# A change to a kernel

A Trainium2 kernel in raw Bass. Each change is traced through the code before it is run; then its result is given, and at the end why.

## The inputs

From the reference program:

~~~python
kernel_name = 'mk_audio_tower_d2_tok_audfeat768_r4_24239d'
~~~

The reference program's inputs, by name, type and shape:

~~~text
x: float32 [4, 64, 750]
L0_tok_w_t3: float32 [1, 4, 3]
L0_tok_b_t3: float32 [1]
L0_tok_w_c3: float32 [1, 4, 3]
L0_tok_b_c3: float32 [1]
L0_tok_w_t5: float32 [1, 4, 5]
L0_tok_b_t5: float32 [1]
L0_tok_w_c5: float32 [1, 4, 5]
L0_tok_b_c5: float32 [1]
L0_tok_w_t7: float32 [1, 4, 7]
L0_tok_b_t7: float32 [1]
L0_tok_w_c7: float32 [1, 4, 7]
L0_tok_b_c7: float32 [1]
L0_attn_Wq: float32 [192, 192]
L0_attn_Wk: float32 [192, 192]
L0_attn_Wv: float32 [192, 192]
L0_attn_Wo: float32 [192, 192]
L0_ffn_norm_w: float32 [192]
L0_ffn_router_w: float32 [8, 192]
L0_ffn_gate_w: float32 [8, 384, 192]
L0_ffn_up_w: float32 [8, 384, 192]
L0_ffn_down_w: float32 [8, 192, 384]
L1_attn_wq: float32 [192, 768]
L1_attn_wk: float32 [192, 768]
L1_attn_wv: float32 [192, 768]
L1_attn_wproj: float32 [768, 192]
L1_attn_bproj: float32 [192]
L1_attn_rk_v: float32 [30, 64]
L1_attn_rk_h: float32 [30, 64]
L1_attn_rv_v: float32 [30, 64]
L1_attn_rv_h: float32 [30, 64]
L1_ffn_Ws: float32 [192, 8]
L1_ffn_bs: float32 [8]
L1_ffn_W1: float32 [8, 192, 768]
L1_ffn_b1: float32 [8, 768]
L1_ffn_W2: float32 [8, 768, 192]
L1_ffn_b2: float32 [8, 192]
~~~

## The kernel

This version passes the check below. Parts that the changes do not touch are left out, as marked.

~~~python
import itertools
import numpy as np
import concourse.bass as bass
from concourse import mybir
from contextlib import ExitStack
F32 = mybir.dt.float32
F32R = mybir.dt.float32r
I32 = mybir.dt.int32
U32 = mybir.dt.uint32
ALU = mybir.AluOpType
ACT = mybir.ActivationFunctionType
AX = mybir.AxisListType
B, D, L = 4, 64, 750
# ... lines 14 to 19 left out
HALF = L // 2
# ... lines 21 to 57 left out
def conv_weights(w, b):
    out = np.zeros((17, 7, 4, 3), w[0].dtype)
    for k, width in enumerate(KS):
        at = 3 - width // 2
        for i in range(B):
            out[4 * i:4 * i + 4, at:at + width, i, k] = w[k][0]
        out[16, 3, :, k] = b[k][0]
    return out.reshape(17, 7, 12)
class Chain:
    def __init__(self, eng, sem):
        self.eng, self.sem, self.n = eng, sem, 0
    def __call__(self, ins):
        self.n += 1
        ins.then_inc(self.sem, 1)
        self.eng.wait_ge(self.sem, self.n)
# ... lines 73 to 85 left out
def token_mixer_and_attention(nc, keep, A, h, ident):
    ctx = ExitStack()
    with ctx:
        def sb(name, shape, dt=F32):
            return ctx.enter_context(nc.sbuf_tensor(name, shape, dt))
        def sem(name):
            return keep.enter_context(nc.semaphore(name))
# ... lines 93 to 129 left out
        S = sb("S", [128, L])
# ... lines 131 to 148 left out
        s_x, s_w, s_cst = sem("s_x"), sem("s_w"), sem("s_cst")
        s_id = sem("s_id")
        s_a, s_v, s_g = sem("s_a"), sem("s_v"), sem("s_g")
        s_xt, s_xtc = sem("s_xt"), sem("s_xtc")
        s_mean, s_var = sem("s_mean"), sem("s_var")
        s_std, s_sd = sem("s_std"), sem("s_sd")
        s_stat, s_statT, s_pool = sem("s_stat"), sem("s_statT"), sem("s_pool")
        s_conv, s_wgt, s_rows, s_rowc = sem("s_conv"), sem("s_wgt"), sem("s_rows"), sem("s_rowc")
        s_bm, s_usq, s_v0, s_phi, s_phiT, s_phic, s_S = (sem(n) for n in (
            "s_bm", "s_usq", "s_v0", "s_phi", "s_phiT", "s_phic", "s_S"))
        s_basis, s_qk, s_Mx, s_xy = (sem(n) for n in ("s_basis", "s_qk", "s_Mx", "s_xy"))
        s_vps, s_T3, s_C, s_Cc = sem("s_vps"), sem("s_T3"), sem("s_C"), sem("s_Cc")
        s_G, s_Gc, s_F = sem("s_G"), sem("s_Gc"), sem("s_F")
        s_u0, s_u0c = sem("s_u0"), sem("s_u0c")
        s_y, s_yn, s_yt, s_ytc, s_o, s_h = (sem(n) for n in ("s_y", "s_yn", "s_yt", "s_ytc", "s_o", "s_h"))
# ... lines 164 to 205 left out
        def _(pe):
# ... lines 207 to 235 left out
            for b in range(B):
                for c in range(CH):
                    at = 3 * (b * CH + c)
                    last = nc.tensor.matmul(ps[1][0:P, at:at + 3], xd[:, b, c * P:(c + 1) * P],
# ... lines 240 to 289 left out
            for b in range(B):
# ... lines 291 to 293 left out
                for f in range(2):
                    for n in range(2):
                        last = nc.tensor.matmul(ps[2 * f + n][0:NF, 0:HALF], sel[:, b, f, :],
                                                (phiT if f == 0 else S)[:, n * HALF:(n + 1) * HALF],
# ... lines 298 to 328 left out
        def _(act):
            link = Chain(act, s_a)
            for g in range(3):
                act.wait_ge(s_xt, g + 1)
                nc.scalar.activation(xT[:].rearrange("p c b d -> p (c b d)")[:, g * 512:(g + 1) * 512],
                                     ps[g][0:P, :], ACT.Copy).then_inc(s_xtc, 1)
# ... lines 335 to 344 left out
            nc.scalar.activation(poolT[:, 3:3 + 4 * P], ps[3][0:17, 0:4 * P], ACT.Copy)
            nc.scalar.activation(poolT[:, 3 + 4 * P:3 + L], ps[4][0:17, 0:2 * P], ACT.Copy)
            nc.scalar.activation(poolC[:, 3:3 + D], ps[5][0:17, 0:D], ACT.Copy).then_inc(s_pool, 1)
# ... lines 348 to 353 left out
            nc.scalar.activation(phiT[:, 0:4 * P], ps[0][:, 0:4 * P], ACT.Copy)
            nc.scalar.activation(phiT[:, 4 * P:L], ps[1][:, 0:2 * P], ACT.Copy).then_inc(s_phic, 1)
            act.wait_ge(s_u0, 1)
            nc.scalar.activation(u0row[:, 0:2, :].rearrange("p b e -> p (b e)"), ps[6][0:P, 0:2 * E], ACT.Copy)
            nc.scalar.activation(u0row[:, 2:4, :].rearrange("p b e -> p (b e)"), ps[7][0:P, 0:2 * E],
                                 ACT.Copy).then_inc(s_u0c, 1)
            for b in range(B):
                act.wait_ge(s_C, b + 1)
                nc.scalar.activation(C[:, b, :], ps[7][0:NF, 0:E + H0], ACT.Copy).then_inc(s_Cc, 1)
            for b in range(B):
# ... lines 364 to 366 left out
                for n in range(2):
                    last = nc.scalar.activation(G1[:, n * HALF:(n + 1) * HALF], ps[n][0:NF, 0:HALF], ACT.Copy)
                last.then_inc(s_Gc, 1)
            for t in range(NT):
# ... lines 371 to 373 left out
                nc.scalar.activation(yT[:, t % 2, :, :].rearrange("f k p -> f (k p)"), ps[6 + t % 2][0:96, 0:2 * P],
                                     ACT.Copy).then_inc(s_ytc, 1)
        @block.vector
        def _(dve):
# ... lines 378 to 398 left out
            v.sem_inc(s_stat, 1)
# ... lines 400 to 408 left out
            for k in range(3):
                rows, slot = (slice(0, D), slice(D, 2 * D))[k % 2], k // 2
# ... lines 411 to 436 left out
            link(v.reciprocal(rs[:], rs[:]))
# ... lines 438 to 451 left out
            v.sem_inc(s_phi, 1)
# ... lines 453 to 457 left out
            v.sem_inc(s_Mx, 1)
# ... lines 459 to 475 left out
            for b in range(B):
                dve.wait_ge(s_Gc, b + 1)
                for n in range(2):
                    at = slice(n * HALF, (n + 1) * HALF)
                    last = v.tensor_tensor(Ft[:, b, at], G1[:, at], ps[2 + n][0:NF, 0:HALF], ALU.mult)
# ... lines 481 to 487 left out
            for t in range(NT):
# ... lines 489 to 491 left out
                link(v.reciprocal(rden[:, t % 2, :], ps[t % 2][0:P, E:E + H0]))
# ... lines 493 to 500 left out
NE, SLOT = 8, 128
# ... lines 502 to 505 left out
ROW_PARTS = (slice(0, 112), slice(112, P))
class Moe:
    def __init__(self, name, top, width, gated):
# ... lines 509 to 511 left out
        self.rest = self.tiles - RING * self.turns
        assert 2 <= self.rest
# ... lines 514 to 517 left out
def moe(nc, keep, A, h, ident, cfg, out):
    name, top, S, turns, rest = cfg.name, cfg.top, cfg.tiles, cfg.turns, cfg.rest
    ctx = ExitStack()
    with ctx:
        def sb(n, shape, dt=F32):
            return ctx.enter_context(nc.sbuf_tensor(f"{name}_{n}", shape, dt))
        def sem(n):
            return keep.enter_context(nc.semaphore(f"{name}_{n}"))
# ... lines 526 to 537 left out
        at = sb("at", [P, top, NT], BF16)
# ... lines 539 to 556 left out
        pr = sb("pr", [P, NT, NE])
# ... lines 558 to 593 left out
        s_w, s_r, s_z, s_X, s_cst = sem("w"), sem("r"), sem("z"), sem("X"), sem("cst")
        s_v, s_ln, s_sd, s_n, s_xn = sem("v"), sem("ln"), sem("sd"), sem("n"), sem("xn")
        s_rt, s_rc, s_lg, s_ls, s_ex, s_m, s_rank, s_pos = (sem(k) for k in (
            "rt", "rc", "lg", "ls", "ex", "m", "rank", "pos"))
        s_eid, s_num, s_b, s_who = sem("eid"), sem("num"), sem("b"), sem("who")
        s_col, s_turn = sem("col"), sem("turn")
        s_in = [sem(f"in{j}") for j in range(RING)]
        s_st = [sem(f"st{j}") for j in range(RING)]
        s_xt, s_xc, s_gu, s_sg, s_h, s_ht, s_hc, s_c, s_y = (sem(k) for k in (
            "xt", "xc", "gu", "sg", "h", "ht", "hc", "c", "y"))
        s_got, s_out, s_res = [sem(f"got{b}") for b in range(B)], sem("out"), sem("res")
        block = ctx.enter_context(nc.Block())
        @block.sync
        def _(sp):
            sp.dma_start(wr[:], A[f"{name}_wr"]).then_inc(s_r, 16)
            sp.dma_start(row[:], A[f"{name}_row"].partition_broadcast(P)).then_inc(s_r, 16)
# ... lines 610 to 621 left out
            for j in range(RING):
                sp.wait_ge(s_st[j], 16 * (turns + 1 + (j < rest)))
# ... lines 624 to 631 left out
            if out is not None:
# ... lines 633 to 639 left out
        def _(pool):
# ... lines 641 to 688 left out
            with pool.Fori(0, turns) as i:
                for j in range(RING):
# ... lines 691 to 695 left out
                    pool.sem_inc(s_turn, 1)
                    gather(j)
                    pool.wait_ge(s_y, RING * i + (j + 2))
                    pool.sem_inc(s_turn, 1)
                    scatter(j)
            for j in range(rest):
                pool.wait_ge(s_st[j], 16 * (turns + 1))
            pool.tensor_copy(rows[:, 0:rest, 1], give[:, RING * turns:S]).then_inc(s_col, 1)
            pool.wait_ge(s_col, 2 * RING * turns + 2)
            for j in range(rest):
                pool.wait_ge(s_y, RING * turns + j + 2)
                scatter(j)
            for j in range(RING):
                pool.wait_ge(s_in[j], 16 * (turns + 1))
                pool.wait_ge(s_st[j], 16 * (turns + 1 + (j < rest)))
        @block.tensor
        def _(pe):
# ... lines 713 to 767 left out
            pe.sem_inc(s_ht, 1)
            pe.sem_inc(s_c, 1)
# ... lines 770 to 772 left out
            def turn(i, count, ahead):
# ... lines 774 to 800 left out
            with pe.Fori(0, turns) as i:
                turn(i, RING, RING)
            turn(turns, rest, rest - 2)
        @block.scalar
        def _(act):
# ... lines 806 to 810 left out
            for t in range(NT):
# ... lines 812 to 814 left out
                nc.scalar.activation(xnT[:, t % RING, :, :].rearrange("d k p -> d (k p)"),
                                     psG[t % 2][0:96, t // 2 % 2, 0:2 * P], ACT.Copy).then_inc(s_rc, 1)
            act.wait_ge(s_ls, 1)
            nc.scalar.activation(lg[:], lg[:], ACT.Exp).then_inc(s_ex, 1)
            def columns(buf):
                nc.scalar.activation(xgT[0:96, buf, :, :].rearrange("d k p -> d (k p)"), psX[0:96, 0:2 * SLOT],
                                     ACT.Copy).then_inc(s_xc, 1)
            if not cfg.gated:
                act.wait_ge(s_z, 2)
            for j in range(2):
                act.wait_ge(s_xt, j + 1)
                columns(j)
            def turn(i, count, ahead):
                for j in range(count):
# ... lines 829 to 836 left out
                    if j < ahead:
                        act.wait_ge(s_xt, RING * i + (j + 3))
                        columns(j % 2)
            with act.Fori(0, turns) as i:
                turn(i, RING, RING)
            turn(turns, rest, rest - 2)
        @block.vector
        def _(dve):
# ... lines 845 to 856 left out
            link(v.reciprocal(rstd[:], rstd[:]))
# ... lines 858 to 861 left out
            if cfg.gated:
                dve.wait_ge(s_sd, 2)
                link(v.reciprocal(msq[:], msq[:]))
# ... lines 865 to 884 left out
            link(v.reciprocal(lm[:], lm[:]))
            link(v.tensor_tensor(pr[:], lg[:], lm[:].unsqueeze(2).broadcast_to([P, NT, NE]), ALU.mult))
            dve.wait_ge(s_z, 2)
            for k in range(top):
                link(v.tensor_reduce(pe_[:, k, :], pr[:], AX.X, ALU.max))
                link(v.tensor_tensor(tmp[:], pr[:], pe_[:, k, :].unsqueeze(2).broadcast_to([P, NT, NE]), ALU.is_equal))
# ... lines 891 to 896 left out
                if k + 1 < top:
                    link(v.scalar_tensor_tensor(pr[:].rearrange("p t e -> p (t e)"),
                                                oh[:, k, :, :].rearrange("p t e -> p (t e)"), -2.0,
                                                pr[:].rearrange("p t e -> p (t e)"), ALU.mult, ALU.add))
# ... lines 901 to 932 left out
            link(v.tensor_copy(at[:], posi[:, 1]))
            link(v.tensor_copy(lane[:], posi[:, 0]))
            v.tensor_tensor(tile0[:].rearrange("p k t s -> p (k t) s"),
                            at[:].rearrange("p k t -> p (k t)").unsqueeze(2).broadcast_to(shape),
# ... lines 937 to 958 left out
            v.sem_inc(s_h, 1)
            v.sem_inc(s_hc, 1)
            v.sem_inc(s_y, 1)
# ... lines 962 to 969 left out
            def turn(i, count, ahead):
# ... lines 971 to 982 left out
            with dve.Fori(0, turns) as i:
                turn(i, RING, RING)
            turn(turns, rest, rest - 1)
# ... lines 986 to 1011 left out
NH, HD, GRID, REACH = 12, 64, 27, 14
HG = 6
AHEAD = 10
QLO = 4
LW = 1 + 28 * GRID
HP = 14 * GRID
PART = (0, L - HP)
NPR = HG // 2
NVG = -(-(L - 1) // GRID)
SCALE = HD ** -0.5
RV, RH, ONE, DEN = 64, 96, 127, 95
CLS = 28 * 20 + 27
V_SETS = [(range(a, min(a + 6, NVG - 1)), GRID) for a in range(0, NVG - 1, 6)] \
    + [(range(NVG - 1, NVG), L - 1 - GRID * (NVG - 1))]
FULL = L - 1 - GRID * (NVG - 1)
H_SETS = [(range(a, min(a + 6, FULL)), NVG) for a in range(0, FULL, 6)] \
    + [(range(a, min(a + 6, GRID)), NVG - 1) for a in range(FULL, GRID, 6)]
NV, NHS = len(V_SETS), len(H_SETS)
NSET = NV + NHS + 1
TABLE_SETS = (
    ("v", ((range(0, 6), GRID), (range(6, 12), GRID))),
    ("v", ((range(12, 18), GRID), (range(18, 24), GRID))),
    ("v", ((range(24, NVG - 1), GRID), (range(NVG - 1, NVG), FULL))),
    ("h", ((range(0, 6), NVG), (range(6, 12), NVG))),
    ("h", ((range(12, 16), NVG), (range(16, FULL), NVG))),
    ("h", ((range(FULL, 24), NVG - 1), (range(24, GRID), NVG - 1))),
)
NTS = len(TABLE_SETS) + 1
def relative_inputs(f):
    def rows(table, n, g):
        at = np.zeros(n, int) if g is None else np.clip(np.arange(n) - g, -REACH, REACH) + REACH + 1
        return table[at]
    out = {}
    for key, v, hh in (("rq", f["L1_attn_rk_v"], f["L1_attn_rk_h"]), ("rv", f["L1_attn_rv_v"], f["L1_attn_rv_h"])):
        for side, table, n, count in (("v", v, NVG, NVG), ("h", hh, GRID, GRID)):
            t = np.zeros((128, count + 1, 64), table.dtype)
            for g in range(count + 1):
# ... lines 1049 to 1052 left out
                else:
                    at = RV if side == "v" else RH
                    t[at:at + n + 1, g] = r
# ... lines 1056 to 1060 left out
    oh[(j - 1) // GRID, j] = 1
    oh[RH - 64 + (j - 1) % GRID, j] = 1
    oh[NVG, 0] = oh[RH - 64 + GRID, 0] = 1
# ... lines 1064 to 1075 left out
def window_attention(nc, keep, A, h, ident):
    ctx = ExitStack()
    with ctx:
        def sb(n, shape, dt=F32):
            return ctx.enter_context(nc.sbuf_tensor(f"a1_{n}", shape, dt))
        def sem(n):
            return keep.enter_context(nc.semaphore(f"a1_{n}"))
        w = {k: sb("w" + k, [96, 2, HG * HD]) for k in "qkv"}
        wp = sb("wp", [128, NPR, E])
        rqv, rvv = sb("rqv", [128, NVG + 1, 64]), sb("rvv", [128, NVG + 1, 64])
        rqh, rvh = sb("rqh", [128, GRID + 1, 64]), sb("rvh", [128, GRID + 1, 64])
# ... lines 1087 to 1089 left out
        work = sb("work", [128, HG, LW])
        pairs = sb("pairs", [128, NPR, LW])
        vhi, vlo = sb("vhi", [P, CH, HG, 128], F32R), sb("vlo", [P, CH, HG, HD], F32R)
        hnT = sb("hnT", [96, 2, L + 1])
        turned = sb("turned", [128, NPR, 2 * HP])
        PT = turned[0:P, 0:2, :]
# ... lines 1096 to 1102 stand in the diff
        mean = sb("mean", [P, NT])
        rstd = sb("rstd", [P, NT])
        mv_ = PT[:, 0, 6 * NT:8 * NT].rearrange("p (t s) -> p t s", s=2)
        nmx = sb("nmx", [P, 2, CH])
        mrow = sb("mrow", [CH, 2, P], F32R)
        psS = [ctx.enter_context(nc.psum_tensor(f"a1_S{i}", [128, 2, 512], F32)) for i in range(2)]
        psM = ctx.enter_context(nc.psum_tensor("a1_M", [128, 2, 512], F32))
# ... lines 1110 to 1116 stand in the diff
        PER = {
            "tokens_normal": CH,
            "tokens_turned": 3,
            "columns_ready": 3,
            "k_product": 6,
            "khi_ready": 6,
            "klo_ready": 6,
            "q_product": 6,
            "pairs_ready": 6,
# ... lines 1126 to 1129 left out
            "pairs_turned": 6,
# ... lines 1131 to 1139 left out
            "scores_ready": 72,
            "exp_ready": 72,
            "exp_rest": 72,
            "values_added": 72,
            "out_dve": 12,
            "out_act": 12,
# ... lines 1146 to 1152 stand in the diff
        }
        sg = {n: sem(n) for n in PER}
        dens = nc.dram_tensor("a1_dens", (HG, L), F32, kind="Internal").ap()
        rdens = nc.dram_tensor("a1_rdens", (HG, L + 1), F32, kind="Internal").ap()
        s_dr, s_dc, s_dw = sem("dr"), sem("dc"), sem("dw")
        s_md, s_db = [sem("md0"), sem("md1")], sem("db")
        def waiter(eng, i):
            def wait(name, k):
                eng.wait_ge(sg[name], i * PER[name] + k)
            return wait
        k_banks = (psS[0], psS[1], psM)
        q_banks = (psS[1], psS[0], psO)
        rv_banks = (psO[:, 0], psO[:, 1], psS[0][:, 0], psS[0][:, 1])
        xt_banks = (psS[0][0:96, 0], psS[0][0:96, 1], psS[1][0:96, 0])
        t_banks = (psS[0][:, 0], psS[0][:, 1], psO[:, 0], psO[:, 1])
        block = ctx.enter_context(nc.Block())
        @block.sync
        def _(sp):
# ... lines 1171 to 1175 left out
            sp.dma_start(bp[:], A["a1_bp"].partition_broadcast(P)).then_inc(s_bpw, 16)
            load_weights(0)
            for t, k in ((rqv, "rqv"), (rqh, "rqh"), (rvv, "rvv"), (rvh, "rvh")):
                sp.dma_start(t[:], A["a1_" + k]).then_inc(s_w, 16)
            with sp.Fori(0, B) as i:
                wait = waiter(sp, i)
                for half in range(2):
                    def max_row(u):
                        wait("max_row", u + 1)
# ... lines 1185 to 1190 stand in the diff
                    wait("v_product", (half + 1) * CH)
                    load_weights(1 - half)
                    sp.dma_start(wp[:], A["a1_wp"][:, half * NPR:(half + 1) * NPR]).then_inc(s_wp, 16)
                    for u in range(u0, u0 + HG):
                        if u + 2 < u0 + HG:
                            max_row(u + 2)
                        wait("out_dve", u + 1)
                        sp.dma_start(dens[u % HG:u % HG + 1, 0:HP], work[DEN:DEN + 1, u % HG, 0:HP]).then_inc(s_dr, 16)
# ... lines 1199 to 1214 stand in the diff
            pool.memset(klo[64:128].bitcast(F32), 0.0)
            pool.memset(qlo[64:128].bitcast(F32), 0.0)
            pool.memset(work[0:64, :, L:LW], 0.0)
            pool.memset(work[64:128], 0.0).then_inc(s_oz, 1)
            pool.wait_ge(s_oz, 1)
# ... lines 1220 to 1233 stand in the diff
                            wait("scores_ready", (u - QLO + 1) * CH)
                        pool.tensor_tensor(qlo[0:ONE, u % HG % QLO, :], work[0:ONE, u % HG, 0:L],
                                           qhi[0:ONE, u % HG, :].bitcast(F32), ALU.subtract
                                           ).then_inc(sg["qlo_ready"], 1)
        def group_sets():
            for m, (gs, n) in enumerate(V_SETS):
# ... lines 1240 to 1242 left out
        def group_tokens(view, side, g, n):
            lo = g * (GRID if side == "v" else NVG)
            return view[:, :, lo:lo + n]
        def grid_rows(view, first, gs, n):
            lo = first + GRID * gs[0]
            return view[:, :, lo:lo + n * len(gs)].rearrange("p h (g n) -> p h g n", n=n)
        def grid_columns(view, first, gs, n):
            return view[:, :, first:first + GRID * n].rearrange("p h (n g) -> p h n g", g=GRID)[
                :, :, :, gs[0]:gs[0] + len(gs)]
        def relative_rows(eng, wait, half, par, copy, done):
            for m, (side, runs) in enumerate(TABLE_SETS):
                wait("table_product", half * NTS + m + 1)
                rows, at = (NVG + 1, RV) if side == "v" else (GRID + 1, RH)
                dst = work[at:at + rows, par::2, :]
                for z, (gs, n) in enumerate(runs):
                    src = t_banks[m % 4][64 * z + 32 * par:64 * z + 32 * par + rows, 0:len(gs) * NPR * n]
# ... lines 1259 to 1262 left out
                last.then_inc(sg[done], 1)
            m = NTS - 1
            wait("table_product", half * NTS + m + 1)
            copy(work[RV:RV + NVG + 1, par::2, L - 1], t_banks[m % 4][32 * par:32 * par + NVG + 1, 0:NPR])
            copy(work[RH:RH + GRID + 1, par::2, L - 1], t_banks[m % 4][32 * par:32 * par + GRID + 1, NPR:2 * NPR]
                 ).then_inc(sg[done], 1)
        @block.tensor
        def _(pe):
            def token_columns(i):
                wait = waiter(pe, i)
                for c in range(CH):
# ... lines 1274 to 1277 left out
                    if c % 2:
                        last.then_inc(sg["tokens_turned"], 1)
                wait("columns_ready", 3)
            def project(which, bank, pr, done):
                col = pr * 128
                for a in range(2):
                    for k in range(2):
                        lo = a * HALF + (which == "q")
                        last = nc.tensor.matmul(bank[:, a, 0:HALF], w[which][:, k, col:col + 128],
                                                hnT[:, k, lo:lo + HALF], start=(k == 0), stop=(k == 1))
                last.then_inc(sg[done], 1)
            def keys(i, half):
                pe.wait_ge(s_wh, 96 * i + 48 * (half + 1))
                for pr in range(NPR):
                    project("k", k_banks[pr], pr, "k_product")
            def turn(i, last_batch):
                wait = waiter(pe, i)
                for half in range(2):
                    u0 = half * HG
                    wait("khi_ready", half * NPR + NPR)
                    wait("klo_ready", half * NPR + NPR)
                    for pr in range(NPR):
                        project("q", q_banks[pr], pr, "q_product")
                    def token_values(c):
                        if c >= 2:
                            wait("vlo_ready", half * CH + c - 1)
                        for k in range(2):
                            last = nc.tensor.matmul(psS[1][0:P, c % 2, 0:HG * HD], hnT[:, k, c * P:(c + 1) * P],
# ... lines 1306 to 1322 stand in the diff
                                if a < len(gs):
                                    last = nc.tensor.matmul(
                                        t_banks[m % 4][64 * z:64 * z + 64, a * NPR * n:(a + 1) * NPR * n],
                                        table[:, gs[a] + 1, :], group_tokens(q, side, gs[a], n), start=True, stop=True)
                        last.then_inc(sg["table_product"], 1)
                    m = NTS - 1
                    bank_free(m)
                    nc.tensor.matmul(t_banks[m % 4][0:64, 0:NPR], rqv[:, 0, :], pairs[:, :, L - 1], start=True, stop=True)
                    nc.tensor.matmul(t_banks[m % 4][0:64, NPR:2 * NPR], rqh[:, 0, :], pairs[:, :, L - 1], start=True,
                                     stop=True).then_inc(sg["table_product"], 1)
                    def row_scores(u, c, bank):
# ... lines 1334 to 1338 left out
                        last.then_inc(sg["row_scores"], 1)
                    def max_to_row(u, out):
                        wait("max_ready", (u + 1) * CH)
                        nc.tensor.transpose(out, nmx[:, u % 2, :], ident[0:P, 0:P]).then_inc(sg["max_turned"], 1)
                    def scores(u, c):
# ... lines 1344 to 1347 left out
                        if wd >= u0 * CH + 2:
                            wait("exp_ready", wd - 1)
                        at = slice(c * P, (c + 1) * P)
                        q1, q2 = qhi[:, u % HG, :], qlo[:, u % HG % QLO, :]
                        for x, (kk, qq) in enumerate(((khi, q1), (khi, q2), (klo, q1))):
                            for a in range(2):
                                last = nc.tensor.matmul(psS[wd % 2][0:P, a, 0:HP], kk[:, u % HG, at],
                                                        qq[:, PART[a]:PART[a] + HP], start=(x == 0),
                                                        stop=(x == 2))
                        last.then_inc(sg["scores_ready"], 1)
                    def values(u, c):
                        wd = u * CH + c
                        wait("exp_rest", wd + 1)
                        if c == 0 and u > u0:
                            wait("out_dve", u)
                            wait("out_act", u)
                        for a in range(2):
                            at = slice(a * HP, (a + 1) * HP)
                            nc.tensor.matmul(psO[:, a, 0:HP], vhi[:, c, u % HG, :], Phi[:, wd % 2, at],
                                             start=(c == 0), stop=False)
                            nc.tensor.matmul(psO[0:HD, a, 0:HP], vlo[:, c, u % HG, :], Phi[:, wd % 2, at],
                                             start=False, stop=False)
                            last = nc.tensor.matmul(psO[:, a, 0:HP], vhi[:, c, u % HG, :], Plo[:, wd % 2, at],
                                                    start=False, stop=(c == CH - 1))
                        last.then_inc(sg["values_added"], 1)
                    token_values(1)
                    values_after = {3: 2, 5: 3, 7: 4, 8: 5}
                    for x in range(AHEAD):
                        if x % CH == 0:
                            wait("qhi_ready", u0 + x // CH + 1)
                        if x >= 2:
                            wait("max_ready", u0 * CH + x - 1)
                        row_scores(u0 + x // CH, x % CH, (psS[0], psM)[x % 2])
                        if x in values_after:
                            token_values(values_after[x])
                        if x == CH:
                            max_to_row(u0, psO[0:CH, 0, 0:P])
                    wait("max_ready", u0 * CH + AHEAD - (1 - AHEAD % 2))
                    scores(u0, 0)
                    wait("vlo_ready", (half + 1) * CH)
                    for wd in range(u0 * CH, (u0 + HG) * CH):
                        u, c = divmod(wd, CH)
                        if wd + 1 < (u0 + HG) * CH:
                            scores(*divmod(wd + 1, CH))
                        mu, mc = divmod(wd + AHEAD, CH)
                        if mu < u0 + HG:
# ... lines 1394 to 1398 left out
                        if wd > u0 * CH:
                            values(*divmod(wd - 1, CH))
                        if mc == CH - 1 and mu < u0 + HG:
                            max_to_row(mu, psM[0:CH, 0, 384:384 + P])
                    values(u0 + HG - 1, CH - 1)
                    wait("exp_ready", (half + 1) * 36)
                    if half == 0:
                        keys(i, 1)
                    elif not last_batch:
                        token_columns(i + 1)
                        keys(i + 1, 0)
                    ahead = half == 0 or not last_batch
                    wait("out_dve", u0 + HG)
                    wait("out_act", u0 + HG)
# ... lines 1413 to 1424 left out
                    for m, side, gs, n in group_sets():
                        bank_done(m)
                        for a, g in enumerate(gs):
                            for par in range(2):
                                last = nc.tensor.matmul(
                                    out_bank(m)[64 * par:64 * par + 64, a * NPR * n:(a + 1) * NPR * n],
                                    (rvv if side == "v" else rvh)[:, g + 1, :],
                                    group_tokens(work[:, par::2, :], side, g, n), start=True, stop=True)
                        last.then_inc(sg["rel_product"], 1)
                    m = NSET - 1
                    bank_done(m)
                    for par in range(2):
                        for x, (table, at) in enumerate(((rvv, L - 1), (rvh, CLS))):
                            last = nc.tensor.matmul(out_bank(m)[64 * par:64 * par + 64, 0:NPR], table[:, 0, :],
                                                    work[:, par::2, at], start=(x == 0), stop=(x == 1))
                    last.then_inc(sg["rel_product"], 1)
# ... lines 1441 to 1444 left out
                    for c in range(CH):
# ... lines 1446 to 1448 left out
                        for pr in range(NPR):
                            last = nc.tensor.matmul(psM[0:P, c % 2, 0:E], pairs[:, pr, c * P:(c + 1) * P],
                                                    wp[:, pr, :], start=(pr == 0), stop=(pr == NPR - 1))
                        last.then_inc(sg["projected"], 1)
            token_columns(0)
            keys(0, 0)
# ... lines 1455 to 1457 left out
            with pe.Fori(0, B - 1) as i:
                turn(i, False)
            turn(B - 1, True)
        @block.scalar
        def _(act):
            act.wait_ge(s_oh, 32)
            for hh in range(HG):
                nc.scalar.activation(khi[64:128, hh, :], oh, ACT.Copy)
                last = nc.scalar.activation(vhi[:, :, hh, 64:128], ohT, ACT.Copy)
# ... lines 1467 to 1469 left out
            def token_columns(i):
                wait = waiter(act, i)
                for g in range(3):
                    wait("tokens_turned", g + 1)
                    if g == 0:
                        nc.scalar.activation(hnT[:, :, L:L + 1], xt_banks[0][:, 0:2 * P].rearrange(
                            "d (k p) -> d k p", k=2)[:, :, 0:1], ACT.Copy)
                    nc.scalar.activation(
                        hnT[:, :, 2 * g * P:2 * (g + 1) * P].rearrange("d k (c p) -> d c k p", p=P),
                        xt_banks[g][:, 0:4 * P].rearrange("d (c k p) -> d c k p", c=2, k=2), ACT.Copy
                        ).then_inc(sg["columns_ready"], 1)
            def keys(i, half):
                wait = waiter(act, i)
                for pr in range(NPR):
                    wait("k_product", half * NPR + pr + 1)
                    for par in range(2):
                        last = nc.scalar.activation(
                            khi[0:64, 2 * pr + par, :].rearrange("p (a l) -> p a l", a=2),
                            k_banks[pr][64 * par:64 * par + 64, :, 0:HALF], ACT.Copy)
                    last.then_inc(sg["khi_ready"], 1)
            def turn(i, last_batch):
                wait = waiter(act, i)
                for half in range(2):
                    u0 = half * HG
                    for pr in range(NPR):
# ... lines 1495 to 1500 stand in the diff
                    wait("table_rows_dve", (half + 1) * NTS)
                    wait("work_ready", half * NPR + NPR)
                    for x in range(HG + 2):
                        if x < HG:
                            nc.scalar.activation(qhi[0:ONE, x, :], work[0:ONE, x, 0:L], ACT.Copy
                                                 ).then_inc(sg["qhi_ready"], 1)
                        if x >= 2:
                            c = x - 2
                            wait("v_product", half * CH + c + 1)
                            nc.scalar.activation(vhi[:, c, :, 0:64],
                                                 psS[1][0:P, c % 2, 0:HG * HD].rearrange("p (h d) -> p h d", d=HD),
                                                 ACT.Copy).then_inc(sg["vhi_ready"], 1)
                    def output(u):
# ... lines 1514 to 1524 stand in the diff
                            wd = u * CH + c
                            wait("scores_ready", wd + 1)
                            if wd >= u0 * CH + 2:
                                wait("values_added", wd - 1)
                            for to in (Phi, PT):
                                last = nc.scalar.activation(to[:, wd % 2, :].rearrange("p (a l) -> p a l", a=2),
                                                            psS[wd % 2][0:P, :, 0:HP], ACT.Exp, scale=SCALE)
                            last.then_inc(sg["exp_ready"], 1)
                            if c == 0 and u > u0:
                                output(u - 1)
                    output(u0 + HG - 1)
                    if half == 0:
                        keys(i, 1)
                    elif not last_batch:
                        token_columns(i + 1)
                        keys(i + 1, 0)
                    for m, (gs, n) in enumerate(V_SETS):
                        wait("rel_product", half * NSET + m + 1)
                        k = len(gs)
                        nc.scalar.activation(
                            grid_rows(pairs, 1, gs, n),
                            rv_banks[m % 4][:, 0:k * NPR * n].rearrange("p (g h n) -> p h g n", h=NPR, n=n),
                            ACT.Copy).then_inc(sg["rel_v_copied"], 1)
            token_columns(0)
            keys(0, 0)
            with act.Fori(0, B - 1) as i:
                turn(i, False)
            turn(B - 1, True)
        @block.vector
        def _(dve):
# ... lines 1555 to 1567 left out
            link(v.reciprocal(rstd[:], rstd[:]))
            dve.wait_ge(s_bpw, 16)
            def normalise(i):
                for c in range(CH):
                    t = i * CH + c
                    v.tensor_scalar(nb[:, c, :], h[:, bass.ds(t, 1), :].rearrange("p o e -> p (o e)"),
                                    mean[:, bass.ds(t, 1)], rstd[:, bass.ds(t, 1)], ALU.subtract,
                                    ALU.mult).then_inc(sg["tokens_normal"], 1)
# ... lines 1576 to 1584 stand in the diff
                            klo[0:64, 2 * pr + par, :].rearrange("p (a l) -> p a l", a=2),
                            k_banks[pr][64 * par:64 * par + 64, :, 0:HALF],
                            khi[0:64, 2 * pr + par, :].bitcast(F32).rearrange("p (a l) -> p a l", a=2),
                            ALU.subtract)
                    last.then_inc(sg["klo_ready"], 1)
            def turn(i, last_batch):
                wait = waiter(dve, i)
                for half in range(2):
                    u0 = half * HG
                    for pr in range(NPR):
                        wait("pairs_ready", half * NPR + pr + 1)
                        for par in range(2):
                            last = v.tensor_copy(work[0:64, 2 * pr + par, 0:L], pairs[64 * par:64 * par + 64, pr, 0:L])
                        last.then_inc(sg["work_ready"], 1)
                    relative_rows(dve, wait, half, 1, lambda o, x: v.tensor_copy(o, x), "table_rows_dve")
                    def maxima(u, c, bank):
                        wait("row_scores", u * CH + c + 1)
                        v.tensor_reduce(nmx[:, u % 2, c:c + 1], bank[0:P, :, 0:376], AX.XY, ALU.max,
                                        negate=True).then_inc(sg["max_ready"], 1)
                    def to_row(u, src):
                        wait("max_turned", u + 1)
                        v.tensor_copy(mrow[:, u % 2, :], src).then_inc(sg["max_row"], 1)
                    def values_rest(c):
                        wait("vhi_ready", half * CH + c + 1)
                        v.tensor_tensor(vlo[:, c, :, :],
                                        psS[1][0:P, c % 2, 0:HG * HD].rearrange("p (h d) -> p h d", d=HD),
                                        vhi[:, c, :, 0:64].bitcast(F32), ALU.subtract).then_inc(sg["vlo_ready"], 1)
                    for x in range(AHEAD):
                        if x == AHEAD - 1:
                            for c in range((AHEAD - 1) // 2, CH):
                                values_rest(c)
                        maxima(u0 + x // CH, x % CH, (psS[0], psM)[x % 2])
                        if x == CH:
# ... lines 1618 to 1628 stand in the diff
                            normalise(i + 1)
                        for c in range(CH):
                            wd = u * CH + c
                            mu, mc = divmod(wd + AHEAD, CH)
                            if mu < u0 + HG:
                                if mc == 0:
                                    dve.wait_ge(s_md[mu % 2], i * (96 * 6) + 96 * (mu // 2))
                                maxima(mu, mc, psM)
                            wait("exp_ready", wd + 1)
                            v.tensor_tensor(Plo[:, wd % 2, :], PT[:, wd % 2, :], Phi[:, wd % 2, :].bitcast(F32),
# ... lines 1639 to 1653 stand in the diff
                        wait("rel_product", half * NSET + mm + 1)
                        k = len(gs)
                        dst = grid_columns(pairs, 1, gs, n)
                        v.tensor_tensor(dst, dst, rv_banks[mm % 4][:, 0:k * NPR * n].rearrange(
                            "p (g h n) -> p h n g", h=NPR, n=n), ALU.add).then_inc(sg["rel_h_added"], 1)
                    mm = NSET - 1
# ... lines 1660 to 1666 stand in the diff
                        v.tensor_tensor(pairs[:, :, at], pairs[:, :, at], rdb[:, :, at], ALU.mult
                                        ).then_inc(sg["out_divided"], 1)
                    divide(0)
                    divide(1)
                    for c in range(CH):
                        if c + 2 < CH:
# ... lines 1673 to 1677 left out
                        v.tensor_tensor(hc, hc, psM[0:P, c % 2, 0:E], ALU.add).then_inc(sg["h_updated"], 1)
                    wait("h_updated", (half + 1) * CH)
            normalise(0)
            keys(0, 0)
            dve.wait_ge(s_og, 1)
            dve.wait_ge(s_oz, 1)
            with dve.Fori(0, B - 1) as i:
                turn(i, False)
            turn(B - 1, True)
# ... lines 1687 to 1725 left out
~~~

## The check

Each version is built for the chip and then run in the instruction-level simulator with its race detector on. The run must end, and the outputs must be finite and agree with the reference within bounds. A version can fail by a data race, a semaphore race, a deadlock, NaN or inf, wrong values, a read of memory that it has not written, or a refusal by the build. The simulator fills memory that was never written with NaN and refuses most reads of bytes that still belong to an earlier tile.

## Change 1, to the kernel above

~~~diff
--- before.py
+++ after.py
@@ -1096,7 +1096,7 @@
         Phi, Plo = sb("Phi", [P, 2, 2 * HP], F32R), sb("Plo", [P, 2, 2 * HP], F32R)
         nb = pairs[0:P].rearrange("p a l -> p (a l)")[:, 0:CH * E].rearrange("p (c e) -> p c e", e=E)
         rdb = qhi[:].bitcast(F32)[:, 0:NPR, :]
-        dcol = PT[0:L // 10, 0, 0:HG * 10].rearrange("p (h s) -> p h s", s=10)
+        dcol = sb("dcol", [L // 10, HG, 10])
         oh = pairs[64:128, NPR - 1, 0:L]
         ohT = PT[:, 1, 0:CH * 64].rearrange("p (c d) -> p c d", d=64)
         st = PT[:, 0, 0:6 * NT].rearrange("p (t s) -> p t s", s=6)
@@ -1110,7 +1110,6 @@
         psO = ctx.enter_context(nc.psum_tensor("a1_O", [128, 2, 512], F32))
         s_bpw = sem("bpw")
         s_bp = sem("bp")
-        s_turn = sem("turn")
         s_wh, s_wp = sem("wh"), sem("wp")
         s_w, s_oh, s_oz, s_og = sem("w"), sem("oh"), sem("oz"), sem("og")
         s_v, s_ln, s_sd = sem("v"), sem("ln"), sem("sd")
@@ -1146,7 +1145,7 @@
             "rel_product": 2 * NSET,
             "rel_v_copied": 2 * NV,
             "rel_h_added": 2 * (NHS + 1),
-            "inverse_ready": 2,
+            "inverse_ready": 2 * NPR,
             "out_divided": 12,
             "projected": 12,
             "h_updated": 12,
@@ -1185,6 +1184,19 @@
                         for c in range(CH):
                             sp.dma_start(qhi[ONE:ONE + 1, u % HG, c * P:(c + 1) * P].bitcast(F32),
                                          mrow[c:c + 1, u % 2, :].bitcast(F32)).then_inc(s_md[u % 2], 16)
+                    def inverse(pr):
+                        two = slice(2 * pr, 2 * pr + 2)
+                        sp.wait_ge(s_dr, (2 * i + half) * (32 * HG) + 64 * (pr + 1))
+                        sp.dma_start(dcol[:, two, :], dens[two].rearrange("h (p s) -> p h s", s=10)).then_inc(s_dc, 16)
+                        wait("inverse_ready", half * NPR + pr + 1)
+                        sp.dma_start(rdens[two, 1:L + 1].rearrange("h (p s) -> p h s", s=10), dcol[:, two, :]
+                                     ).then_inc(s_dw, 16)
+                        sp.dma_start(rdens[two, 0:1].rearrange("h s -> s h"), dcol[L // 10 - 1:L // 10, two, 9],
+                                     allow_slow_non_contiguous=True).then_inc(s_dw, 16)
+                        sp.wait_ge(s_dw, (2 * i + half) * (32 * NPR) + 32 * (pr + 1))
+                        for par in range(2):
+                            sp.dma_start(rdb[64 * par:64 * par + 64, pr, 0:L],
+                                         rdens[2 * pr + par, 0:L].partition_broadcast(64)).then_inc(s_db, 16)
                     u0 = half * HG
                     max_row(u0)
                     max_row(u0 + 1)
@@ -1199,16 +1211,8 @@
                         wait("out_act", u + 1)
                         sp.dma_start(dens[u % HG:u % HG + 1, HP:L], work[DEN:DEN + 1, u % HG, HP:L]
                                      ).then_inc(s_dr, 16)
-                    sp.wait_ge(s_dr, (2 * i + half + 1) * (32 * HG))
-                    sp.dma_start(dcol, dens.rearrange("h (p s) -> p h s", s=10)).then_inc(s_dc, 16)
-                    wait("inverse_ready", half + 1)
-                    sp.dma_start(rdens[:, 1:L + 1].rearrange("h (p s) -> p h s", s=10), dcol).then_inc(s_dw, 16)
-                    sp.dma_start(rdens[:, 0:1].rearrange("h s -> s h"), dcol[L // 10 - 1:L // 10, :, 9],
-                                 allow_slow_non_contiguous=True).then_inc(s_dw, 16)
-                    sp.wait_ge(s_dw, (2 * i + half + 1) * 32)
-                    for par in range(2):
-                        sp.dma_start(rdb[64 * par:64 * par + 64, :, 0:L],
-                                     rdens[par::2, 0:L].partition_broadcast(64)).then_inc(s_db, 16)
+                        if u % 2:
+                            inverse(u % HG // 2)
             sp.wait_ge(s_wh, 48 * (2 * B + 1))
         @block.gpsimd
         def _(pool):
@@ -1220,14 +1224,6 @@
             with pool.Fori(0, B) as i:
                 wait = waiter(pool, i)
                 for half in range(2):
-                    for pr in range(NPR):
-                        wait("pairs_ready", half * NPR + pr + 1)
-                        pool.sem_inc(s_turn, 1)
-                        columns = turned[:, pr, :].rearrange("p (b a) -> p a b", a=NVG)
-                        pool.tensor_copy(columns[:, 0:GRID, :],
-                                         pairs[:, pr, 0:GRID * GRID].rearrange("p (a b) -> p a b", b=GRID))
-                        pool.tensor_copy(columns[:, GRID, 0:FULL], pairs[:, pr, GRID * GRID:L - 1]
-                                         ).then_inc(sg["pairs_turned"], 1)
                     for u in range(half * HG, half * HG + HG):
                         wait("qhi_ready", u + 1)
                         if u % HG >= QLO:
@@ -1306,17 +1302,19 @@
                                                     w["v"][:, k, :],
                                                     start=(k == 0), stop=(k == 1))
                         last.then_inc(sg["v_product"], 1)
-                    wait("pairs_ready", half * NPR + 1)
+                    wait("pairs_turned", half * NPR + 1)
                     token_values(0)
                     wait("pairs_ready", half * NPR + NPR)
                     def bank_free(m):
+                        if m == 0:
+                            wait("pairs_turned", half * NPR + 2)
+                        if m == 2:
+                            wait("pairs_turned", half * NPR + NPR)
                         if m >= 4:
                             wait("table_rows_act", half * NTS + m - 3)
                             wait("table_rows_dve", half * NTS + m - 3)
                     for m, (side, runs) in enumerate(TABLE_SETS):
                         bank_free(m)
-                        if m == 3:
-                            wait("pairs_turned", half * NPR + NPR)
                         table, q = (rqv, pairs) if side == "v" else (rqh, turned)
                         for a in range(max(len(gs) for gs, n in runs)):
                             for z, (gs, n) in enumerate(runs):
@@ -1495,6 +1493,17 @@
                         wait("q_product", half * NPR + pr + 1)
                         nc.scalar.activation(pairs[:, pr, 0:L].rearrange("p (a l) -> p a l", a=2),
                                              q_banks[pr][:, :, 0:HALF], ACT.Copy).then_inc(sg["pairs_ready"], 1)
+                        columns = turned[:, pr, 0:GRID * NVG].rearrange("p (b a) -> p b a", a=NVG)
+                        lo, hi = q_banks[pr][:, 0, :], q_banks[pr][:, 1, :]
+                        cut, at = 13 * GRID, 14 * GRID - HALF
+                        nc.scalar.activation(columns[:, :, 0:13], lo[:, 0:cut].rearrange("p (a b) -> p b a", b=GRID),
+                                             ACT.Copy)
+                        nc.scalar.activation(columns[:, 0:HALF - cut, 13], lo[:, cut:HALF], ACT.Copy)
+                        nc.scalar.activation(columns[:, HALF - cut:GRID, 13], hi[:, 0:at], ACT.Copy)
+                        nc.scalar.activation(columns[:, :, 14:GRID],
+                                             hi[:, at:at + cut].rearrange("p (a b) -> p b a", b=GRID), ACT.Copy)
+                        nc.scalar.activation(columns[:, 0:FULL, GRID], hi[:, at + cut:HALF - 1], ACT.Copy
+                                             ).then_inc(sg["pairs_turned"], 1)
                     relative_rows(act, wait, half, 0, lambda o, x: nc.scalar.activation(o, x, ACT.Copy),
                                   "table_rows_act")
                     wait("table_rows_act", (half + 1) * NTS)
@@ -1514,11 +1523,11 @@
                         wait("values_added", (u + 1) * CH)
                         rest, rows = 2 * HP - L, (L - 1 - HP) // GRID
                         end = rest + rows * GRID
-                        by_column = work[RH:128, u % HG, 0:GRID * NVG].rearrange("p (b a) -> p a b", a=NVG)
+                        by_column = work[RH:128, u % HG, 0:GRID * NVG].rearrange("p (b a) -> p b a", a=NVG)
                         nc.scalar.activation(work[0:RH, u % HG, HP:L], psO[0:RH, 1, rest:HP], ACT.Copy)
-                        nc.scalar.activation(by_column[:, 14:GRID, :],
-                                             psO[RH:128, 1, rest:end].rearrange("p (a b) -> p a b", b=GRID), ACT.Copy)
-                        nc.scalar.activation(by_column[:, GRID, 0:FULL + 1], psO[RH:128, 1, end:HP], ACT.Copy
+                        nc.scalar.activation(by_column[:, :, 14:GRID],
+                                             psO[RH:128, 1, rest:end].rearrange("p (a b) -> p b a", b=GRID), ACT.Copy)
+                        nc.scalar.activation(by_column[:, 0:FULL + 1, GRID], psO[RH:128, 1, end:HP], ACT.Copy
                                              ).then_inc(sg["out_act"], 1)
                     for u in range(u0, u0 + HG):
                         for c in range(CH):
@@ -1576,9 +1585,11 @@
                 waiter(dve, i)("tokens_normal", CH)
                 hb = h[:, bass.ds(i * CH, CH), :]
                 v.tensor_tensor(hb, hb, bp[:].unsqueeze(1).broadcast_to([P, CH, E]), ALU.add).then_inc(s_bp, 1)
-            def keys(i, half):
+            def keys(i, half, inverse=None):
                 wait = waiter(dve, i)
                 for pr in range(NPR):
+                    if pr == 1 and inverse is not None:
+                        inverse(NPR - 1)
                     wait("khi_ready", half * NPR + pr + 1)
                     for par in range(2):
                         last = v.tensor_tensor(
@@ -1618,11 +1629,15 @@
                             to_row(u0, psO[0:CH, 0, 0:P])
                         if x % 2 and x < AHEAD - 2:
                             values_rest(x // 2)
+                    def inverse(pr):
+                        two = dcol[:, 2 * pr:2 * pr + 2, :]
+                        dve.wait_ge(s_dc, (2 * i + half) * (16 * NPR) + 16 * (pr + 1))
+                        v.reciprocal(two, two).then_inc(sg["inverse_ready"], 1)
                     def output(u):
                         wait("values_added", (u + 1) * CH)
                         v.tensor_copy(work[0:RH, u % HG, 0:HP], psO[0:RH, 0, 0:HP])
-                        v.tensor_copy(work[RH:128, u % HG, 0:GRID * NVG].rearrange("p (b a) -> p a b", a=NVG)[:, 0:14, :],
-                                      psO[RH:128, 0, 0:HP].rearrange("p (a b) -> p a b", b=GRID)
+                        v.tensor_copy(work[RH:128, u % HG, 0:GRID * NVG].rearrange("p (b a) -> p b a", a=NVG)[:, :, 0:14],
+                                      psO[RH:128, 0, 0:HP].rearrange("p (a b) -> p b a", b=GRID)
                                       ).then_inc(sg["out_dve"], 1)
                     for u in range(u0, u0 + HG):
                         if half == 1 and not last_batch and u == u0 + HG - 2:
@@ -1639,15 +1654,17 @@
                                             ALU.subtract).then_inc(sg["exp_rest"], 1)
                             if c == 0 and u > u0:
                                 output(u - 1)
+                            if c == 3 and u > u0 and u % 2 == 0:
+                                inverse(u % HG // 2 - 1)
                             if mc == CH - 1 and mu < u0 + HG:
                                 to_row(mu, psM[0:CH, 0, 384:384 + P])
                     output(u0 + HG - 1)
                     if half == 0:
-                        keys(i, 1)
+                        keys(i, 1, inverse)
                     elif not last_batch:
-                        keys(i + 1, 0)
-                    dve.wait_ge(s_dc, (2 * i + half + 1) * 16)
-                    v.reciprocal(dcol, dcol).then_inc(sg["inverse_ready"], 1)
+                        keys(i + 1, 0, inverse)
+                    else:
+                        inverse(NPR - 1)
                     wait("rel_v_copied", (half + 1) * NV)
                     for m, (gs, n) in enumerate(H_SETS):
                         mm = NV + m
@@ -1660,7 +1677,7 @@
                     wait("rel_product", half * NSET + mm + 1)
                     v.tensor_copy(pairs[:, :, 0], rv_banks[mm % 4][:, 0:NPR]).then_inc(sg["rel_h_added"], 1)
                     wait("rel_h_added", (half + 1) * (NHS + 1))
-                    dve.wait_ge(s_db, (2 * i + half + 1) * 32)
+                    dve.wait_ge(s_db, (2 * i + half + 1) * (32 * NPR))
                     dve.wait_ge(s_bp, i + 1)
                     def divide(c):
                         at = slice(c * P, (c + 1) * P)
~~~

### Trace

1. The hunks, in order.
 - `dcol` leaves `PT` and becomes its own `[75, 6, 10]` tensor.
 - Semaphore `s_turn` is dropped. `PER["inverse_ready"]` goes from 2 to 6.
 - SP gets `inverse(pr)`: per head pair a `dens` read into `dcol`, two writes to `rdens`, two broadcasts into `rdb`. It is called at odd `u`, and the block at the end of the half goes.
 - Pool loses the copies into `turned`.
 - PE waits on `pairs_turned` before `token_values(0)` and at banks 0 and 2; the `m == 3` wait goes.
 - ACT fills `turned` from `q_banks` in five activations.
 - The `by_column` stores in both `output` functions swap loop order.
 - DVE does the reciprocal per pair, at `c == 3` of even `u` and inside `keys`. Its `s_db` target becomes 96 per half.

2. `dcol` space and names. The tensor adds 6·10·4 = 240 bytes per partition. The total cannot be formed, because declarations are left out. Every use is now indexed (`dcol[:, two, :]`). `dcol[74:75, two, 9]` is `[1, 2]` and matches `rdens[two, 0:1]` turned to `[1, 2]`. Each pair slice is written by its DMA before DVE reads it under `s_dc`.

3. Why `PT` had to be left: inverses now run while ACT and DVE use `PT` for exp. A separate tensor removes that overlap.

4. Do the DMA counts identify whole transfers? Each `u` adds 2·16 = 32 to `s_dr`. At `inverse(0)` of half 0, i = 0, the target is 64 and exactly heads 0 and 1 have been issued. At `inverse(2)` it is 192 of 192. In half 1 of batch 3, pair 2 the target is 7·192 + 192 = 1536, again everything issued. `s_dc` has 16 per pair, targets 16, 32, 48, and SP issues the next only after `inverse_ready`. `s_dw` has 32 per pair with targets 32, 64, 96. `s_db` gets 2·16 per pair, 96 per half, equal to `32 * NPR`. Every wait asks for the full count issued, so a later DMA cannot fill in for an earlier one, the hazard the Trainium skill describes under why a DMA increments its semaphore by 16.

5. `rdb` aliases `qhi` heads 0 to 2 and is now written mid-half. Who still reads those heads? `inverse(0)` runs after `wait("out_dve", u + 1)` for u = 1, and `output(1)` waits for `values_added` 12. PE issues every `scores` of head 0 before those values; the Trainium skill's TensorE page says matmuls complete in program order. Pair 1 writes head 1 after head 3's output, and pair 2 writes head 2 after head 5's. Pool reads `qhi` head 0 to make `qlo` head 0, which scores need; the wait itself stands in left-out lines near `scores`. The `max_row` DMA into head 0's row 127 likewise precedes those scores. `row_scores` looks ahead, never back. In the next half ACT rewrites `qhi` after `work_ready`, which DVE gives after `divide`, past `s_db`.

6. Can SP block itself? At u = 1 SP first does `max_row(3)`, which needs DVE's `to_row(3)` at wd + 10 = 23, so wd = 13. It then stores head 1 and enters `inverse(0)`. DVE serves it at u = 2, c = 3, wd = 15. Before that, at wd = 14, DVE meets mu = 4, mc = 0 and wants `s_md[0]` at 192: heads 0 and 2, both issued by the u = 0 trip. Head 3's row was issued before `inverse(0)`, so scores of head 3 are fed. At u = 2 `max_row(4)` follows, long before PE needs head 4 at wd 23. At u = 3 `max_row(5)` needs wd = 25, and `inverse(1)` is served at wd = 27. No cycle forms.

7. The last pair: DVE calls it inside `keys` at `pr == 1`, after pair 0's `klo`. That needs `khi_ready`, hence PE's keys and `s_wh`, whose `load_weights(1 - half)` SP issued before the `u` loop. For i + 1 the weights are the same early load. The closure `inverse` keeps the old `i` and `half`, although `keys` gets i + 1. The last half of the last batch calls `inverse(NPR - 1)` directly. Increments number three per half and fit `half * NPR + pr + 1`.

8. Reuse across halves. `dens` is rewritten only after its read met `s_dc`. `dcol` is rewritten after `s_dw`, which covers both readers. `rdens` is rewritten after the new half's outputs, behind DVE's `s_db` wait. Reads of `work[DEN]` finish before `s_dr` and thus before the inverse chain ends.

9. `turned` from PSUM: does every element arrive? `cut` = 351, `at` = 378 − 375 = 3. Rows 0–12 come from `lo[0:351]`. Row 13 takes columns 0–23 from `lo[351:375]` and 24–26 from `hi[0:3]`. Rows 14–26 come from `hi[3:354]`, 351 values. Row 27 takes `hi[354:374]`, 20 = `FULL`. All 749 tokens land at b·28 + a, where `lo = g * NVG` reads them. Shapes are `[128, 27, 13]` on both sides, and ACT may read PSUM and write SBUF in fp32.

10. Are the banks held until ACT is done? `q_banks` are `psS[1]`, `psS[0]`, `psO`. `token_values(0)` writes `psS[1]` after `pairs_turned` 1. Table bank 0, on `psS[0]`, waits for 2, and m = 1 follows it. Banks 2 and 3 on `psO` wait for 3. The first reader of `turned` is m = 3, covered by m = 2's wait, so dropping the old wait costs nothing. ACT increments on its fifth activation and its queue is strict FIFO.

11. `turned` against the old half's `PT`: DVE's last read gives `exp_rest` 36, PE waits for it in `values`, and later `q_product` reaches ACT. PE's old reads of `turned` precede its new `q_product` on the same queue.

12. Pool's removed waits: its remaining work starts at `qhi_ready`, which ACT gives after `work_ready` and both `table_rows` waits. Old `qlo` slots were read before the new `q_product`. No printed line waits on the removed `s_turn`.

13. `by_column`: the new slices `[:, :, 14:GRID]` and `[:, 0:FULL + 1, GRID]` index b first, then a. Sources are `[32, 27, 13]` from columns 6 to 357 and 21 values from 357 to 378; DVE's is `[32, 27, 14]` from 378 values. With the b-first view the same bytes are stored. CLS = 20·28 + 27 is still written by the last store.

14. No fault was found. The riskiest access is the early DMA into `rdb` over `qhi`; `wait("out_dve", u + 1)` with `values_added` behind it closes it. The unseen `scores` waits and unformed space total leave some doubt. The forecast is that the version passes.

Verdict before the run: it passes the check (chance of passing: 83 in 100).

### Result

The version passed the check. It also gave the right result on a Trainium2 chip.

## Why change 1 passed

A near version failed with a data race:

~~~text
PsumBankConflict: PSUM bank conflict (core 0): PE WRITE(a1_S1) and the earlier Activation READ(a1_S1) both use PSUM bank 2, partitions 0-31, and nothing orders them: the earlier instruction is Activation instruction #216 and engine PE is only synchronized with Activation instructions through #214.
Prior Instruction I-7110 : ACT Activation out=[dt.float32@a1_turned_set+13:[[2268, 128], [28, 24]]] in=[dt.float32@a1_S1_set+351:[[1024, 128], [1, 24]], 0, 1, 0] func=ActivationFunctionType.Copy 
[cut]
~~~

From that version to this one:

~~~diff
--- before.py
+++ after.py
@@ -1303,8 +1303,12 @@
                                                     start=(k == 0), stop=(k == 1))
                         last.then_inc(sg["v_product"], 1)
-                    wait("pairs_ready", half * NPR + 1)
+                    wait("pairs_turned", half * NPR + 1)
                     token_values(0)
                     wait("pairs_ready", half * NPR + NPR)
                     def bank_free(m):
+                        if m == 0:
+                            wait("pairs_turned", half * NPR + 2)
+                        if m == 2:
+                            wait("pairs_turned", half * NPR + NPR)
                         if m >= 4:
                             wait("table_rows_act", half * NTS + m - 3)
@@ -1312,6 +1316,4 @@
                     for m, (side, runs) in enumerate(TABLE_SETS):
                         bank_free(m)
-                        if m == 3:
-                            wait("pairs_turned", half * NPR + NPR)
                         table, q = (rqv, pairs) if side == "v" else (rqh, turned)
                         for a in range(max(len(gs) for gs, n in runs)):
~~~

The change could most easily have broken at the q banks. ACT used to read each `q_banks[pr]` once, for `pairs`, and `pairs_ready` closed that read. Now five more activations read the same bank to fill `turned`, so `pairs_ready` no longer means that the bank is free. `pairs_turned`, on the fifth activation, means that.

PE reuses the banks at once. `token_values(0)` writes `psS[1]`, the bank of pair 0, and now waits for `wait("pairs_turned", half * NPR + 1)`. Table banks 0 and 1 are `psS[0]`, guarded by `pairs_turned` 2 at `m == 0`. Banks 2 and 3 are `psO`, guarded by `NPR` at `m == 2`, which also covers the first read of `turned` at m = 3.

The near version had `pairs_ready` at the first place. Its message names the ACT read at `a1_S1_set+351`, 24 elements, output at `turned` +13. That is `lo[:, cut:HALF]`, the second column activation, #216. PE was ordered through #214, likely the `pairs` copy. The PE write is likely `token_values(0)`. The near version also lacked the waits at banks 0 and 2. At bank 0 the third `pairs_ready`, waited for just before, already orders the reads of pairs 0 and 1, as ACT's queue is strict FIFO; at bank 2 the reads of pair 2 were left unordered, though no run shows a failure there.

The rule comes from the message and from the Trainium skill's PSUM page: two engines on one bank and quadrant must be ordered, reads included.

The trace in hindsight. Step 10 decided it: it listed the q banks, their next PE writers and the `pairs_turned` count that guards each. Recounted: `cut` 351, `at` 3, 27·27 + 20 = 749 tokens, five activations, and 7·192 + 192 = 1536.

Step 5 rested partly on left-out waits in `scores`, and step 2 could form no space total. The pass settles both for the simulator's check: the build found space, and no race on `rdb` over `qhi` was reported. The right result on a chip agrees, though one result there does not by itself prove the ordering.

To carry over. When a change adds later reads of a PSUM bank after an existing evacuation, check that each next writer of that bank waits for a semaphore that proves the last new read done, such as the one on that read or on a later activation of the same engine, not just for the one on the first copy.
